# A change to a kernel

A Trainium2 kernel in raw Bass for eight cores. Each change is traced through the code before it is run; then its result is given, and at the end why.

## The inputs

From the reference program:

~~~python
kernel_name = 'mk_flamingo_gated_d2_seqx_r4_2a418d'
~~~

The reference program's inputs, by name, type and shape, before any split over the cores:

~~~text
x: float32 [8, 100, 256]
ctx_768: float32 [8, 361, 192]
mask_BxS2_bk0: bool [8, 361]
g_xattn: float32 [2]
g_ffn: float32 [2]
L0_xattn_Wq: float32 [256, 512]
L0_xattn_Wk: float32 [192, 512]
L0_xattn_Wv: float32 [192, 512]
L0_xattn_Wo: float32 [512, 256]
L0_xattn_bo: float32 [256]
L0_ffn_wf: float32 [256, 256]
L0_ffn_uf: float32 [256, 256]
L0_ffn_bf: float32 [256]
L0_ffn_wi: float32 [256, 256]
L0_ffn_ui: float32 [256, 256]
L0_ffn_bi: float32 [256]
L0_ffn_wc: float32 [256, 256]
L0_ffn_uc: float32 [256, 256]
L0_ffn_bc: float32 [256]
L0_ffn_wo: float32 [256, 256]
L0_ffn_uo: float32 [256, 256]
L0_ffn_bo: float32 [256]
L0_ffn_in_c: float32 [256]
L1_xattn_ln_x_g: float32 [192]
L1_xattn_ln_x_b: float32 [192]
L1_xattn_ln_l_g: float32 [256]
L1_xattn_ln_l_b: float32 [256]
L1_xattn_qn_g: float32 [64]
L1_xattn_kn_g: float32 [64]
L1_xattn_Wq: float32 [256, 256]
L1_xattn_Wkv: float32 [512, 192]
L1_xattn_Wlkv: float32 [512, 256]
L1_xattn_Wo: float32 [256, 256]
L1_xattn_bo: float32 [256]
L1_ffn_router_w: float32 [32, 256]
L1_ffn_router_bias: float32 [32]
L1_ffn_gate_w: float32 [32, 128, 256]
L1_ffn_up_w: float32 [32, 128, 256]
L1_ffn_down_w: float32 [32, 256, 128]
L1_ffn_sgate_w: float32 [512, 256]
L1_ffn_sup_w: float32 [512, 256]
L1_ffn_sdown_w: float32 [256, 512]
~~~

## The kernel

This version passes the check below. Parts that the changes do not touch are left out, as marked.

~~~python
import concourse.bass as bass
from concourse import mybir
from contextlib import ExitStack
NCORES = 8
NB = 8
S = 100
D = 256
KD = D // 128
C = 192
CR = C - 128
L = 361
LE = L + 1
LT = 3
LP = LT * 128
# ... lines 15 to 17 left out
DH = 64
I0 = H0 * DH
I1 = H1 * DH
# ... lines 21 to 32 left out
class Jobs:
    def __init__(self, first, ring, last, seq):
        self.banks = first + [ring[n % len(ring)] for n in range(len(seq) - len(first) - len(last))] + last
        self.at, self.count, self.high = {}, {}, {}
# ... lines 37 to 39 left out
        for n, (key, kind) in enumerate(seq):
# ... lines 41 to 48 left out
    def bank(self, key):
# ... lines 50 to 55 left out
        at = self.at[key]
        same = [n for n in range(at) if self.banks[n] is self.banks[at]]
        return self.left[same[-1]] if same else None
def build(nc, x, consts_in, ctx, ctx_t, mask, rows, w0, wo0, wffn, wlat, wctx, wo1, wrt, wmoe, ident_in, out):
    F = mybir.dt.float32
# ... lines 61 to 65 left out
    with ExitStack() as stack, ExitStack() as early, ExitStack() as late:
        def sb(name, shape, dt=F, where=stack):
            return where.enter_context(nc.sbuf_tensor(name, shape, dt))
        def sem(name):
            return stack.enter_context(nc.semaphore(name))
# ... lines 71 to 109 left out
        Wlat = sb("Wlat", [128, KD, 3 * I1])
        Wctx = sb("Wctx", [128, 2, 2 * I1])
# ... lines 112 to 114 left out
        V1 = sb("V1", [128, LT + 1, I1])
        scratch = sb("scratch", [128, D])
        bnc = sb("bnc", [128, LT, 6])
        mvc = sb("mvc", [128, LT, 2])
        rstdc = sb("rstdc", [128, LT])
        ssk = sb("ssk", [128, LT * H1])
        rk = sb("rk", [128, LT * H1])
# ... lines 122 to 125 left out
        raw_k, raw_v, raw_q = (w_raw[0][:, i * KD * I0:(i + 1) * KD * I0] for i in range(3))
# ... lines 127 to 130 left out
        ctok = in_slot1(0, LT * C, LT)
        cval = in_slot1(LT * C, 2 * LP, 2)
        kraw = in_slot1(LT * C + 2 * LP, LT * I1, LT)
        ksq = in_slot1(LT * C + 2 * LP + LT * I1, LT * I1, LT)
# ... lines 135 to 145 left out
        v0 = sb("v0", [128, 2, LT, I0], F, early)
# ... lines 147 to 160 left out
        o1T = sb("o1T", [128, KD, S], F, late)
        yT = sb("yT", [128, KD, S], F, late)
        logit = sb("logit", [S, NE], F, late)
        prob = sb("prob", [S, NE + 8], F, late)
        rest = sb("rest", [S, NE + 8], F, late)
        top = sb("top", [S, 8], F, late)
        w_tok = sb("w_tok", [S, NE], F, late)
        lmax = sb("lmax", [S, 1], F, late)
        lsum = sb("lsum", [S, 1], F, late)
        lrec = sb("lrec", [S, 1], F, late)
        sil = sb("sil", [128, 2, GROUP * S], F, late)
        hid = PTs
        late.close()
        bank = [stack.enter_context(nc.psum_tensor(f"bank{i}", [128, 512], F)) for i in range(8)]
        SLOT = [0] + list(range(2, NGROUPS)) + [1]
        def part(g, p):
            return w_raw[SLOT[g]][:, p * PART:(p + 1) * PART]
        names = ["ld_x", "ld_xrest", "ld_small", "ld_wv", "ld_wo", "ld_ctok", "ld_l1", "ld_wf", "ld_mask", "stored",
                 "init",
                 "link",
                 "plink",
                 "tanh_g", "whi", "zeroed", "biased", "k_split", "q_split", "wv_split", "wo_split", "ct_high", "ct_split",
                 "st0", "rs0", "xn0", "st1", "rs1", "xn1",
                 "j1", "e1a", "e1v", "h1",
# ... lines 185 to 191 stand in the diff
        sems = {n: sem(n) for n in names}
# ... lines 193 to 199 stand in the diff
        ld_wk = [sem("ld_wk0"), sem("ld_wk1")]
        ld_wq = [sem("ld_wq0"), sem("ld_wq1")]
        ld_we = [sem(f"ld_we{g}") for g in range(NGROUPS)]
        def around0(p, place):
            b, c = divmod(p, H0 // 2)
            n = b + 1
            first = [[("v", b, 2)], [("xt", n), ("wo", b - 1)], [("v", n, 0), ("x1", b - 1)], [("k", n, 1)]]
            if b % 2 == 0:
                second = [[("k", b, 2), ("q", b, 1)], [("k", b, 3), ("gc", b - 2)], [("k", n, 0), ("gf", b - 1)]]
            else:
                second = [[("k", b, 2), ("gc", b - 2)], [("k", b, 3), ("k", n, 0)], [("q", n, 0), ("gf", b - 1)]]
            if b == 0:
                first[1].append(second[1].pop(0))
            second.append([("v", n, 1), ("gi", b - 1), ("ot", b)])
# ... lines 214 to 221 stand in the diff
        AFTER0 = [("gc", NB - 2), ("kt", 0), ("kt", 1), ("wo", NB - 1), ("kt", 2)] + [(n, NB - 1) for n in ("x1", "gf", "gi", "gc")]
        def left_by(key):
            if key[0] == "v":
                return "dve" if key[2] == LT - 1 else "act"
            if key[0] in ("wo", "ct"):
                return "dve"
            return "act" if key[0] in ("ot", "x1", "gf", "gi", "gc", "kv", "kt") else "both"
        J1 = Jobs([bank[i] for i in (4, 5, 0, 1, 6)], [bank[1], bank[6], bank[0]], [bank[i] for i in (4, 5, 3)],
                  [(key, left_by(key)) for key in BEFORE0 + FIRST0 + [k for p in range(HEADS0 // 2) for i in range(2) for k in around0(p, i)] + AFTER0])
        SBANK = [bank[2], bank[3]]
        AHEAD = len(SBANK)
        SB1 = [bank[2], bank[3], bank[0], bank[1]]
        PB1 = [bank[4], bank[5], bank[6], bank[7]]
        ZT, YT = [bank[5], bank[7]], [bank[1], bank[3]]
        OB1, WB1 = [bank[2], bank[5]], [bank[0], bank[1], bank[3], bank[4]]
        GATE, UP, DOWN = [bank[4], bank[5]], [bank[6], bank[7]], [bank[0], bank[1], bank[2], bank[3]]
        SUMS = 1 + NE
        block = stack.enter_context(nc.Block())
        @block.sync
        def _(sp):
            def load_ct(b):
                s = b % 2
                if b >= 2:
# ... lines 245 to 253 left out
            load_half(raw_k, 0, 0, ld_wk)
            load_half(raw_q, 2, 0, ld_wq)
            for i in range(2):
                sp.dma_start(raw_v[:, i * HALF:(i + 1) * HALF], w0[1, i]).then_inc(ld_wv, 16)
            load_half(raw_k, 0, 1, ld_wk)
            load_half(raw_q, 2, 1, ld_wq)
# ... lines 260 to 268 left out
            sp.dma_start(raw_k, wo0).then_inc(ld_wo, 16)
            sp.dma_start(ctok, chunks(ctx, LT)).then_inc(ld_ctok, 16)
# ... lines 271 to 276 left out
            sp.wait_ge(wv_split, 1)
# ... lines 278 to 285 left out
            sp.wait_ge(j1, J1.done(("kt", LT - 1)))
            sp.wait_ge(vcd, LT)
# ... lines 288 to 292 left out
        def _(pool):
# ... lines 294 to 319 left out
                    pool.tensor_scalar(dst, src, ownb[0:width, 0:1], None, ALU.mult).then_inc(done, 1)
                else:
                    n = 1
                    for size in src.shape[1:]:
                        n *= size
                    part = scratch[0:width, 0:n]
                    if len(src.shape) == 3:
                        part = chunks(part, KD)
                    own_result(pool.tensor_scalar(part, src, ownb[0:width, b:b + 1], None, ALU.mult))
                    pool.wait_ge(done, b)
                    pool.tensor_tensor(dst, dst, part, ALU.add).then_inc(done, 1)
                    pool.wait_ge(done, b + 1)
            def choose_x(b):
                pool.wait_ge(e1v, J1.emptied(("wo", b))[1])
                choose(Xo[:, :], X[:, b, :], b, own_x)
            def choose_t(b):
                pool.wait_ge(e1a, J1.emptied(("x1", b))[1])
                choose(xT2o[:, :, :], xT2[:, b % 2, :, :], b, own_t)
            power0(0)
            power0(1)
            pool.wait_ge(whi, 4)
            src = chunks(raw_v, KD)
            own_result(pool.tensor_tensor(Wkv0L[:, 1, :], src[:, 0, :], W0H[:, 1, 0, :].bitcast(F), ALU.subtract))
# ... lines 343 to 348 stand in the diff
            wide = raw_k
            halves = [t[:, :, :].rearrange("p k n -> p (k n)") for t in Wo0]
            own_result(pool.tensor_tensor(halves[0], wide, unit[:, 0:1].broadcast_to(list(wide.shape)), ALU.mult))
            pool.tensor_tensor(halves[1], wide, halves[0].bitcast(F), ALU.subtract).then_inc(wo_split, 1)
            pool.wait_ge(ld_small, 16 * 4)
            for b in range(NB):
                ahead = b % 2 == 0 and b + 2 < NB
                if b:
                    power1(b - 1)
                if ahead:
                    power0(b + 2)
                if b == 1:
                    pool.wait_ge(cst, 1)
                    power(rstdc[:, :], mvc[:, :, 1], LT).then_inc(crs, 1)
                if ahead:
                    power0(b + 3)
                if b:
                    choose_x(b - 1)
                    choose_t(b - 1)
                if b == 2:
                    pool.wait_ge(ld_mask, 16)
                    pool.memset(maskb[:, L:LP], -BIG).then_inc(mask_set, 1)
                    pool.memset(maskb[:, LP:NK1], 0.0).then_inc(mask_set, 1)
                    pool.tensor_scalar(maskb[:, 0:L], mask8[:, :], BIG, -BIG, ALU.mult, ALU.add).then_inc(mask_set, 1)
                if b == NB - 1:
                    pool.wait_ge(kss, 1)
                    own_result(power(rk[:, :], ssk[:, :], LT * H1))
                    view = kraw.rearrange("p t (h d) -> p t h d", d=DH)
                    for i in range(LT):
# ... lines 378 to 382 left out
            pool.wait_ge(st2, 1)
            power(RS[:, 2, 0:1], MV[:, 2, 0, 1:2], 1).then_inc(rs2, 1)
            for i in range(2):
                part = slice(i * H1, (i + 1) * H1)
                pool.wait_ge(qss, i + 1)
                power(rq[:, part], ssq[:, part], H1).then_inc(rqd, 1)
# ... lines 389 to 391 left out
        def _(pe):
# ... lines 393 to 406 left out
            def turn(g):
# ... lines 408 to 410 left out
                for i in range(LT):
                    m = pe.transpose(bank[4 + g % 2][:, i * S:(i + 1) * S], P[:, g % 3, i * 128:(i + 1) * 128], ident[0:S, 0:S])
                m.then_inc(ptd, 1)
            def values0(p):
                b, c = divmod(p, H0 // 2)
                if c == 0:
                    for i in range(LT):
# ... lines 418 to 422 left out
                for i, k in enumerate((128, 128, LR)):
                    for e in range(2):
                        h = 2 * c + e
                        m = pe.matmul(bank[7][e * DH:(e + 1) * DH, c * S:(c + 1) * S], v0[0:k, b % 2, i, h * DH:(h + 1) * DH],
                                      PTs[0:k, e, i * S:(i + 1) * S], start=i == 0, stop=i == LT - 1)
                        if i == LT - 1:
                            m.then_inc(pvd, 1)
            def score0(p):
# ... lines 431 to 439 left out
                for n, (i, j) in enumerate(((0, 0), (0, 1), (1, 0))):
# ... lines 441 to 449 left out
            def gates_of_cell(key):
                name, b = key
                g, dst = {"gf": WF_, "gi": WI_, "gc": WC_}[name], J1.bank(key)
# ... lines 453 to 472 left out
            def beside(key):
                name, b = key[0:2]
                empty(key)
                dst = J1.bank(key)
# ... lines 477 to 496 left out
                elif name == "v":
                    i = key[2]
                    n = min(128, L - i * 128)
                    if b == 0:
                        pe.wait_ge(wv_split, 1)
# ... lines 502 to 516 left out
                elif name == "ot":
# ... lines 518 to 527 left out
                        pe.wait_ge(ld_wf, 16)
                    emptied(("x1", b))
                    pe.wait_ge(celld, b + 1)
                    m = gates(dst, b, WF_)
                elif name == "gi":
                    m = gates(dst, b, WI_)
                elif name == "gc":
                    m = gates(dst, b, WC_)
                elif name == "ct":
                    pe.wait_ge(cnd, 1)
                    for k, r in ((0, 128), (1, CR)):
                        m = pe.transpose(dst[0:r, k * 128:(k + 1) * 128], ctok[:, b, k * 128:k * 128 + r], ident[:, :])
                elif name == "kv":
                    if b == 0:
                        pe.wait_ge(ld_l1, 64)
                    emptied(("ct", b))
                    for k, r in ((0, 128), (1, CR)):
                        m = pe.matmul(dst[:, 0:I1], cval[0:r, k, b * 128:(b + 1) * 128], Wctx[0:r, k, 0:I1], start=k == 0, stop=k == 1)
                elif name == "kt":
                    pe.wait_ge(knd, LT)
                    for k in range(KD):
                        m = pe.transpose(dst[:, k * 128:(k + 1) * 128], kraw[:, b, k * 128:(k + 1) * 128], ident[:, :])
                m.then_inc(j1, 1)
            def keep_busy(n):
# ... lines 552 to 561 stand in the diff
            emptied(("k", 0, 0))
            emptied(("xt", 0))
            pe.wait_ge(init, 4)
            for p in range(HEADS0 // 2):
                turn(2 * p)
                turn(2 * p + 1)
                for key in around0(p, 0):
                    beside(key)
                if p + 1 < HEADS0 // 2:
                    score0(p + 1)
                values0(p)
                for key in around0(p, 1):
                    beside(key)
            def keep_warm(n, free):
                for i in range(n):
                    pe.matmul(free[0:S, :], ident[:, 0:S], WF[:, 0, :, :], start=True, stop=True)
            for key in AFTER0:
                if key == ("x1", NB - 1):
                    pt_wait(HEADS0 - 2)
                    pt_wait(HEADS0 - 1)
                    pe.wait_ge(expd, HEADS0)
                    pe.wait_ge(celld, NB)
                    for last in AFTER0[-3:]:
                        gates_of_cell(last)
                beside(key)
            pe.wait_ge(expd, HEADS0)
            hx = bank[2][0:S, 0:D]
            pe.matmul(hx, twos[:, :], bo_row[:, :], start=True, stop=False)
            pe.wait_ge(own_t, NB)
            for k in range(KD):
                pe.matmul(hx, xT2o[:, k, :], WF[:, WO_, k, :], start=False, stop=False)
# ... lines 593 to 613 stand in the diff
                return m
            pe.wait_ge(z2d, 1)
            turn_to(ZT, zN).then_inc(ztd, 1)
            pe.wait_ge(thd, 1)
            mask_to(0)
            mask_to(1)
            pe.wait_ge(zt_v, 1)
            pe.wait_ge(zt_a, 1)
            def of_latents(dst, lo):
                for k in range(KD):
                    m = pe.matmul(dst[0:S, 0:I1], zT[:, k, :], Wlat[:, k, lo:lo + I1], start=k == 0, stop=k == KD - 1)
                return m
# ... lines 626 to 632 stand in the diff
                    m = pe.matmul(bank[6][:, i * S:(i + 1) * S], Wlat[:, k, i * 128:(i + 1) * 128], zT[:, k, :], start=k == 0, stop=k == KD - 1)
            m.then_inc(qtd, 1)
            of_latents(bank[7], 0).then_inc(qkd, 1)
            def score1(h, lo, n):
                o = DH * (h % 2)
                return pe.matmul(SB1[h][0:S, lo:lo + n], qT1[o:o + DH, h // 2, :], kT1[o:o + DH, h // 2, lo:lo + n], start=False, stop=lo > 0)
            pe.wait_ge(qt_a, 1)
            score1(0, 0, LP)
            score1(1, 0, LP)
            pe.wait_ge(qknd, 1)
            turn_rows(bank[4][:, I1:512], qkn[:, 0:I1], KD).then_inc(qktd, 1)
            score1(2, 0, LP)
            score1(3, 0, LP)
            pe.wait_ge(kt_a, 1)
# ... lines 647 to 663 stand in the diff
                                      start=i == 0, stop=i == 3)
                        if i == 3:
                            m.then_inc(pvd1, 1)
            def out1(c):
                pe.wait_ge(ot_a, c + 1)
# ... lines 669 to 677 stand in the diff
            turn_to(YT, zN).then_inc(ytd, 1)
            pe.wait_ge(yt_v, 1)
            pe.wait_ge(yt_a, 1)
            for k in range(KD):
                m = pe.matmul(bank[2][0:S, 0:NE], yT[:, k, :], Wrt[:, k, :], start=k == 0, stop=k == KD - 1)
            m.then_inc(logd, 1)
            def gate_up(g):
                pe.wait_ge(ld_we[g], 16)
                for p, (dst, ready, left) in enumerate(((GATE[g % 2], gate_d, sild), (UP[g % 2], up_d, hidd))):
                    w = part(g, p)
                    if g >= 2:
                        pe.wait_ge(left, g - 1)
                    for e in range(GROUP):
                        for k in range(KD):
                            at = (k * GROUP + e) * 128
                            m = pe.matmul(dst[:, e * S:(e + 1) * S], w[:, at:at + 128], yT[:, k, :], start=k == 0, stop=k == KD - 1)
                    m.then_inc(ready, 1)
            def down(g):
                w = part(g, 2)
                pe.wait_ge(hidd, g + 1)
                shared = g == NGROUPS - 1
                for e in range(GROUP):
                    if g and not (shared and e):
                        pe.wait_ge(summed, (g - 1) * GROUP + e + 1)
# ... lines 702 to 706 left out
            pe.wait_ge(pt1_a, 2)
            pe.wait_ge(pt1_v, 2)
# ... lines 709 to 715 left out
        def _(act):
            def job(key):
                act.wait_ge(j1, J1.done(key))
            def copy(dst, src, scale=1.0):
                return act.activation(dst, src, ACT.Copy, scale=scale)
            def high(dst, src):
                act.activation(dst, src, ACT.Copy).then_inc(whi, 1)
            def high_half(g, slot, i, loaded):
                act.wait_ge(loaded[i], 16)
                high(W0H[:, g, :, i * 256:(i + 1) * 256], half_of(slot, i))
            def high_ct(b):
# ... lines 727 to 729 left out
                copy(cTs[0][:, s, :, :], cT[:, s, :, :]).then_inc(ct_high, 1)
# ... lines 731 to 736 left out
            def turned(g):
# ... lines 738 to 740 left out
                copy(PTs[:, g % 2, 0:LT * S], bank[4 + g % 2][:, 0:LT * S]).then_inc(pt_a, 1)
            def out_high(b):
                act.wait_ge(normed, b + 1)
                copy(oTh[:, b % 2, :, :], chunks(oT0[:, :], 4)).then_inc(oth, 1)
            def beside(key):
                name, b = key[0:2]
                s = b % 2
                src = J1.bank(key)
                if left_by(key) == "dve":
                    return
                job(key)
                if name == "xt":
                    copy(xnT0[0][:, :, :], chunks(src[:, 0:4 * S], KD)).then_inc(h1, 1)
                elif name == "x1":
                    if b >= 2:
                        act.wait_ge(own_t, b - 1)
                    copy(xT2[:, s, :, :], chunks(src[:, 0:KD * S], KD), 2.0).then_inc(e1a, 1)
                elif name == "k":
                    if key[2] == 0 and b >= 2:
                        act.wait_ge(scored, H0 * (b - 1))
                    copy(kT0[0][:, s, key[2], :], src[:, 0:LE]).then_inc(h1, 1)
                elif name == "v":
                    if key[2] == 0 and b >= 2:
                        act.wait_ge(pvd, H0 * (b - 1))
                    copy(v0[:, s, key[2], :], src[:, :]).then_inc(e1a, 1)
                elif name == "q":
                    i = key[2] * 2
                    copy(qT0[0][:, b // 2 % 2, i:i + 2, :], chunks(src[:, 0:4 * S], 2), DH ** -0.5).then_inc(h1, 1)
                elif name == "ot":
                    copy(inverse_t[:, :], src[:, 0:4 * S]).then_inc(e1a, 1)
                elif name == "gf":
                    if b == 0:
                        act.wait_ge(biased, 1)
                    for i in range(KD):
                        m = act.activation(gate_fi[:, i, :], src[:, i * S:(i + 1) * S], ACT.Tanh, bias=half_bias[:, i:i + 1], scale=0.25)
                    m.then_inc(e1a, 1)
                elif name == "gi":
                    for i in range(KD):
                        m = act.activation(gate_fi[:, KD + i, :], src[:, i * S:(i + 1) * S], ACT.Tanh, bias=half_bias[:, KD + i:KD + i + 1], scale=0.25)
                    m.then_inc(e1a, 1)
                elif name == "gc":
                    for i in range(KD):
                        m = act.activation(gate_c[:, i, :], src[:, i * S:(i + 1) * S], ACT.Tanh, bias=colv[:, BC + i:BC + i + 1], scale=0.5)
                    m.then_inc(e1a, 1)
                elif name == "kv":
                    copy(kraw[:, b, :], src[:, 0:I1])
# ... lines 787 to 796 stand in the diff
                    act.wait_ge(ld_wv, 32)
# ... lines 798 to 809 stand in the diff
                b, c = divmod(p, H0 // 2)
                turned(2 * p)
                if p and p % (H0 // 2) == 0:
                    out_high(p // (H0 // 2) - 1)
                for key in around0(p, 0):
                    beside(key)
                if p + 1 < HEADS0 // 2:
                    exps(2 * p + 2)
                    exps(2 * p + 3)
                for key in around0(p, 1):
                    beside(key)
                if c == 2 and b + 2 < NB:
                    high_ct(b + 2)
            out_high(NB - 1)
            for key in AFTER0:
                beside(key)
            act.wait_ge(hx_done, 1)
# ... lines 827 to 834 stand in the diff
            act.wait_ge(qkd, 1)
            act.activation(sqs[:, 0:I1], bank[4][0:S, 0:I1], ACT.Square).then_inc(sqd, 1)
            act.wait_ge(qtd, 1)
            act.activation(qT1[:, :, :], chunks(bank[6][:, 0:KD * S], KD), ACT.Identity, scale=qk_gain[:, 0:1]).then_inc(qt_a, 1)
            act.wait_ge(qkd, 2)
            act.activation(sqs[:, I1:2 * I1], bank[7][0:S, 0:I1], ACT.Square).then_inc(sqd, 1)
            act.wait_ge(qktd, 1)
            copy(kT1[:, :, LP:NK1], chunks(bank[4][:, I1:I1 + KD * S], KD)).then_inc(kt_a, 1)
            def exps1(h):
                g = HEADS0 + h
                act.wait_ge(maxed1, h + 1)
                act.activation(P1[h][:, 0:NK1], SB1[h][0:S, 0:NK1], ACT.Exp, bias=nmax[:, g:g + 1], scale=rq[:, H1 + h:H1 + h + 1],
                               accum_out=esum[:, g:g + 1]).then_inc(expd1, 1)
            exps1(0)
            act.wait_ge(vd, 1)
            copy(V1[0:S, LT, :], bank[5][0:S, 0:I1]).then_inc(v_a, 1)
            for h in range(1, H1):
                exps1(h)
            for h in (1, 2):
                act.wait_ge(ptd1, h + 1)
                copy(PT1[h], PB1[h][:, 0:4 * S]).then_inc(pt1_a, 1)
            for c in range(2):
                act.wait_ge(pvd1, 2 * c + 2)
                copy(o1T[:, c, :], OB1[c][:, 0:S]).then_inc(ot_a, 1)
            act.wait_ge(ytd, 1)
            copy(yT[:, 1, :], YT[1][:, 0:S]).then_inc(yt_a, 1)
# ... lines 861 to 870 left out
        def _(dve):
# ... lines 872 to 895 left out
            def low_half_k(i, n):
                cols = slice(i * 256, (i + 1) * 256)
                src = half_of(raw_k, i)
                dve.wait_ge(whi, n)
                dve.tensor_tensor(Wkv0L[:, 0, cols], src[:, 0, :], W0H[:, 0, 0, cols].bitcast(F), ALU.subtract)
                dve.tensor_tensor(W0H[CR:128, 0, 1, cols], src[CR:128, 1, :], W0H[CR:128, 0, 1, cols].bitcast(F), ALU.subtract).then_inc(k_split, 1)
            def low_half_q(i, n):
                cols = slice(i * 256, (i + 1) * 256)
                low_part(Wq0L[:, :, cols], half_of(raw_q, i), W0H[:, 2, :, cols], n, q_split)
# ... lines 905 to 909 left out
            def put_bias(b):
                dve.wait_ge(xn0, b + 1)
                own_result(dve.tensor_tensor(X[:, b, :], X[:, b, :], bob[:, 0, :], ALU.add))
# ... lines 913 to 915 left out
            def turned(g):
# ... lines 917 to 919 left out
                dve.tensor_copy(PTs[:, g % 2, 0:LT * S], bank[4 + g % 2][:, 0:LT * S]).then_inc(pt_v, 1)
# ... lines 921 to 926 left out
            def beside(key):
                name, b = key[0:2]
                s = b % 2
                src = J1.bank(key)
                if left_by(key) == "act":
                    return
                if name == "xt":
                    low(key, xnT0[1][:, :, :], chunks(src[:, 0:4 * S], KD), xnT0[0][:, :, :]).then_inc(e1v, 1)
                elif name == "k":
                    c = key[2]
                    low(key, kT0[1][:, s, c, :], src[:, 0:LE], kT0[0][:, s, c, :]).then_inc(e1v, 1)
                elif name == "v":
                    job(key)
                    dve.tensor_copy(v0[0:LR, s, LT - 1, :], src[0:LR, :]).then_inc(e1v, 1)
                elif name == "q":
                    i = key[2] * 2
                    dve.wait_ge(h1, J1.high[key])
                    dve.scalar_tensor_tensor(out=qT0[1][:, b // 2 % 2, i:i + 2, :].rearrange("p k n -> p (k n)"), in0=src[:, 0:4 * S],
                                             scalar=DH ** -0.5, in1=qT0[0][:, b // 2 % 2, i:i + 2, :].bitcast(F).rearrange("p k n -> p (k n)"),
                                             op0=ALU.mult, op1=ALU.subtract).then_inc(e1v, 1)
                elif name == "wo":
                    job(key)
                    dve.scalar_tensor_tensor(out=X[:, b, :], in0=src[0:S, 0:D], scalar=gains[0:S, 0:1], in1=X[:, b, :],
                                             op0=ALU.mult, op1=ALU.add).then_inc(e1v, 1)
                    dve.wait_ge(e1v, J1.emptied(key)[1])
                elif name == "ct":
                    job(key)
                    for k, r in ((0, 128), (1, CR)):
                        m = dve.tensor_scalar(cval[0:r, k, b * 128:(b + 1) * 128], src[0:r, k * 128:(k + 1) * 128],
                                              colv[0:r, LNX_G + k:LNX_G + k + 1], colv[0:r, LNX_B + k:LNX_B + k + 1], ALU.mult, ALU.add)
                    m.then_inc(e1v, 1)
            def normalise(b):
                dve.wait_ge(e1a, J1.emptied(("ot", b))[1])
                dve.wait_ge(pvd, (b + 1) * H0)
                dve.tensor_tensor(oT0[:, :], bank[7][:, 0:4 * S], inverse_t[:, :], ALU.mult).then_inc(normed, 1)
            def out_low(b):
                dve.wait_ge(normed, b + 1)
                dve.wait_ge(oth, b + 1)
                dve.tensor_tensor(oTl[:, b % 2, :, :], chunks(oT0[:, :], 4), oTh[:, b % 2, :, :].bitcast(F), ALU.subtract).then_inc(otl, 1)
            def new_cell(t):
                s = t % 2
                dve.wait_ge(e1a, J1.emptied(("gc", t))[1])
                dve.wait_ge(celld, t + 1)
                dve.scalar_tensor_tensor(out=kept[:, :, :], in0=gate_fi[:, 0:KD, :], scalar=1.0, in1=cell2[:, s, :, :], op0=ALU.add, op1=ALU.mult)
                own_result(dve.scalar_tensor_tensor(out=entered[:, :, :], in0=gate_fi[:, KD:2 * KD, :], scalar=1.0, in1=gate_c[:, :, :],
                                                    op0=ALU.add, op1=ALU.mult))
                dve.scalar_tensor_tensor(out=cell2[:, 1 - s, :, :], in0=kept[:, :, :], scalar=0.5, in1=entered[:, :, :],
                                         op0=ALU.mult, op1=ALU.add).then_inc(celld, 1)
            def x1_norm(b):
                dve.wait_ge(rs1, b + 1)
                standardise(XN1[:, b % 2, :], X[:, b, :], 1, b).then_inc(xn1, 1)
            dve.wait_ge(ld_x, 32)
            for b in range(2):
                stats(X[:, b, :], 0, b, st0)
# ... lines 981 to 994 stand in the diff
                b, c = divmod(p, H0 // 2)
                ahead = b % 2 == 0 and b + 2 < NB
                turned(2 * p + 1)
                if c == 2 and b >= 2:
                    new_cell(b - 2)
                if c == 0 and b:
                    normalise(b - 1)
                if c == 3:
                    sums_inverted(b)
                for key in around0(p, 0):
# ... lines 1005 to 1012 stand in the diff
                if c == 1 and b:
                    stats(X[:, b - 1, :], 1, b - 1, st1)
                if p == 0:
                    dve.wait_ge(tanh_g, 1)
                    dve.tensor_scalar(half_bias[:, :], colv[:, BF:BF + 4], 0.5, None, ALU.mult).then_inc(biased, 1)
                    dve.tensor_scalar(qk_gain[:, :], colv[:, QN_G:QN_G + 1], colv[:, KN_G:KN_G + 1], DH ** -0.5, ALU.mult, ALU.mult)
                    dve.tensor_scalar(cell2[:, 0, :, :], colv[:, IN_C:IN_C + KD].unsqueeze(2).broadcast_to([128, KD, S]), 2.0, None, ALU.mult).then_inc(celld, 1)
                    dve.tensor_scalar(bob[:, 1, :], bob[:, 1, :], gains[0:S, 1:2], None, ALU.mult)
                    own_result(dve.tensor_scalar(bob[:, 0, :], bob[:, 0, :], gains[0:S, 0:1], None, ALU.mult))
                for i, key in enumerate(around0(p, 1)):
# ... lines 1023 to 1031 stand in the diff
                        m = dve.bn_stats(bnc[:, i, :], ctok[:, i, :])
                    own_result(m)
                    for i in range(LT):
                        m = dve.bn_aggr(mvc[:, i, :], bnc[:, i, :])
                    own_result(m)
                    dve.tensor_scalar(mvc[:, :, 1], mvc[:, :, 1], 1e-5, None, ALU.add).then_inc(cst, 1)
                if c == 0 and b == 2:
                    dve.wait_ge(crs, 1)
                    for i in range(LT):
                        m = dve.tensor_scalar(ctok[:, i, :], ctok[:, i, :], mvc[:, i, 0:1], rstdc[:, i:i + 1], ALU.subtract, ALU.mult)
                    m.then_inc(cnd, 1)
                if c == 2 and b == NB - 1:
                    dve.wait_ge(e1a, J1.emptied(("kv", LT - 1))[1])
                    own_result(dve.tensor_reduce(ssk[:, :], ksq.rearrange("p t (h d) -> p t h d", d=DH), AX.X, ALU.add))
                    dve.tensor_scalar(ssk[:, :], ssk[:, :], 1.0 / DH, 1e-16, ALU.mult, ALU.max).then_inc(kss, 1)
                if c in (1, 2) and ahead:
                    n = b + 1 + c
                    dve.wait_ge(ld_xrest, 16)
                    stats(X[:, n, :], 0, n, st0)
                if c >= 2 and ahead:
                    n = b + c
                    dve.wait_ge(rs0, n + 1)
                    standardise(XN0[:, n % 2, :], X[:, n, :], 0, n).then_inc(xn0, 1)
                    put_bias(n)
                if c == 3 and b + 2 < NB:
                    low_ct(b + 2)
            normalise(NB - 1)
            out_low(NB - 1)
            for key in AFTER0:
                if key == ("wo", NB - 1):
                    new_cell(NB - 2)
                if key == ("x1", NB - 1):
                    stats(X[:, NB - 1, :], 1, NB - 1, st1)
                    x1_norm(NB - 1)
                beside(key)
            new_cell(NB - 1)
            dve.wait_ge(own_x, NB)
            dve.wait_ge(thd, 1)
            dve.memset(P1last[:, NK1:512], 0.0)
            own_result(dve.scalar_tensor_tensor(out=Xo[:, :], in0=th[:, :], scalar=gains[0:S, 2:3], in1=Xo[:, :], op0=ALU.mult, op1=ALU.add))
            stats(Xo[:, :], 2, 0, st2)
            dve.wait_ge(rs2, 1)
            standardise(zN[:, :], Xo[:, :], 2, 0).then_inc(z2d, 1)
            dve.wait_ge(z2d, 1)
            own_result(dve.tensor_tensor(Xo[:, :], Xo[:, :], bob[:, 1, :], ALU.add))
# ... lines 1077 to 1091 stand in the diff
                dve.wait_ge(scored1, h + 1)
                own_result(dve.tensor_reduce(nmax[:, g:g + 1], SB1[h][0:S, 0:NK1], AX.X, ALU.max, negate=True))
# ... lines 1094 to 1099 stand in the diff
            dve.wait_ge(ptd1, 4)
            dve.tensor_copy(PT1[3], PB1[3][:, 0:4 * S]).then_inc(pt1_v, 1)
            for h in range(H1):
                dve.wait_ge(wod1, h + 1)
                own_result(dve.scalar_tensor_tensor(out=Xo[:, :], in0=WB1[h][0:S, 0:D], scalar=esum[:, HEADS0 + h:HEADS0 + h + 1], in1=Xo[:, :],
                                                    op0=ALU.mult, op1=ALU.add))
            stats(Xo[:, :], 3, 0, st3)
            dve.wait_ge(rs3, 1)
            standardise(zN[:, :], Xo[:, :], 3, 0).then_inc(y3d, 1)
            dve.wait_ge(ytd, 1)
            dve.tensor_copy(yT[:, 0, :], YT[0][:, 0:S]).then_inc(yt_v, 1)
            def hidden(g):
                dve.wait_ge(sild, g + 1)
                dve.wait_ge(up_d, g + 1)
                if g >= 2:
                    dve.wait_ge(downd, (g - 1) * GROUP)
                dve.tensor_tensor(hid[:, g % 2, :], UP[g % 2][:, 0:GROUP * S], sil[:, g % 2, :], ALU.mult).then_inc(hidd, 1)
            def add_shared():
                dve.wait_ge(downd, SUMS)
                dve.wait_ge(summed, NE)
                dve.scalar_tensor_tensor(out=Xo[:, :], in0=DOWN[0][0:S, 0:D], scalar=gains[0:S, 3:4], in1=Xo[:, :],
                                         op0=ALU.mult, op1=ALU.add).then_inc(summed, 1)
            def add_expert(r):
                dve.wait_ge(downd, r + 1)
# ... lines 1124 to 1128 left out
            own_result(dve.tensor_tensor(logit[:, :], bank[2][0:S, 0:NE], rowb[0:S, 4:ROWS], ALU.add))
# ... lines 1130 to 1207 left out
~~~

## The check

Each version is built for the chip and then run in the instruction-level simulator with its race detector on. The run must end, and the outputs must be finite and agree with the reference within bounds. A version can fail by a data race, a semaphore race, a deadlock, NaN or inf, wrong values, a read of memory that it has not written, or a refusal by the build. The simulator fills memory that was never written with NaN and refuses most reads of bytes that still belong to an earlier tile.

## Change 1, to the kernel above

~~~diff
--- before.py
+++ after.py
@@ -185,7 +185,7 @@
                  "scored", "maxed", "expd", "ptd", "pt_a", "pt_v", "pvd", "recd", "normed", "oth", "otl",
                  "celld", "own_x", "own_t",
                  "cst", "crs", "cnd", "kss", "knd", "mask_set",
-                 "hx_done", "thd", "st2", "rs2", "z2d", "ztd", "zt_a", "zt_v", "qkd", "vd", "sqd", "qss", "rqd", "qknd", "qtd", "vcd", "vc_a",
+                 "hx_done", "thd", "st2", "rs2", "z2d", "ztd", "zt_a", "zt_v", "qkd", "vd", "sqd", "qss", "rqd", "qknd", "qtd", "vcd", "vc_a", "vc_v",
                  "qktd", "qt_a", "kt_a", "v_a", "scored1", "maxed1", "expd1", "ptd1", "pt1_a", "pt1_v", "pvd1", "ot_a", "wod1", "st3", "rs3", "y3d", "ytd", "yt_v", "yt_a",
                  "logd", "lsub", "lexp", "w_done",
                  "gate_d", "up_d", "sild", "hidd", "downd", "summed"]
@@ -193,7 +193,7 @@
         (ld_x, ld_xrest, ld_small, ld_wv, ld_wo, ld_ctok, ld_l1, ld_wf, ld_mask, stored, init, link, plink,
          tanh_g, whi, zeroed, biased, k_split, q_split, wv_split, wo_split, ct_high, ct_split, st0, rs0, xn0, st1, rs1, xn1, j1, e1a, e1v, h1,
          scored, maxed, expd, ptd, pt_a, pt_v, pvd, recd, normed, oth, otl, celld, own_x, own_t, cst, crs, cnd, kss, knd, mask_set,
-         hx_done, thd, st2, rs2, z2d, ztd, zt_a, zt_v, qkd, vd, sqd, qss, rqd, qknd, qtd, vcd, vc_a, qktd, qt_a, kt_a, v_a,
+         hx_done, thd, st2, rs2, z2d, ztd, zt_a, zt_v, qkd, vd, sqd, qss, rqd, qknd, qtd, vcd, vc_a, vc_v, qktd, qt_a, kt_a, v_a,
          scored1, maxed1, expd1, ptd1, pt1_a, pt1_v, pvd1, ot_a, wod1, st3, rs3, y3d, ytd, yt_v, yt_a,
          logd, lsub, lexp, w_done, gate_d, up_d, sild, hidd, downd, summed) = (sems[n] for n in names)
         ld_ct = [sem("ld_ct0"), sem("ld_ct1")]
@@ -214,8 +214,10 @@
             keys = [key for key in (second if place else first)[c] if 0 <= key[1] < NB and (key[0] not in ("xt", "q") or key[1] % 2 == 0)]
             if place == 1 and c < LT and b == 3:
                 keys.append(("ct", c))
+            if b == NB - 1 and c == 3:
+                return [("gi", b - 1)] if place == 0 else [("ot", b)]
             if place == 1 and b == NB - 1:
-                keys += [[("kv", 0)], [("kv", 1), ("kv", 2)], [], []][c]
+                keys += [[("kv", 0)], [("kv", 1), ("kv", 2)], []][c]
             return keys
         BEFORE0 = [("xt", 0), ("k", 0, 0), ("q", 0, 0)]
         FIRST0 = [("k", 0, 1), ("v", 0, 0), ("v", 0, 1)]
@@ -343,6 +345,7 @@
             pool.tensor_tensor(W0H[CR:128, 1, 1, :], src[CR:128, 1, :], W0H[CR:128, 1, 1, :].bitcast(F), ALU.subtract).then_inc(wv_split, 1)
             pool.wait_ge(whi, 6)
             pool.wait_ge(q_split, 1)
+            pool.wait_ge(wv_split, 1)
             pool.tensor_tensor(Wq0L[:, :, 256:512], half_of(raw_q, 1), W0H[:, 2, :, 256:512].bitcast(F), ALU.subtract).then_inc(q_split, 1)
             split_ct1()
             pool.wait_ge(ld_wo, 16)
@@ -552,10 +555,10 @@
                 for i in range(n):
                     pe.matmul(bank[3][0:S, :], P[:, 0, 0:S], P[:, 1, :], start=True, stop=True)
             pe.wait_ge(zeroed, 1)
-            keep_busy(3)
-            for key, n in zip(BEFORE0, (3, 0, 1)):
+            keep_busy(5)
+            for key in BEFORE0:
                 beside(key)
-                keep_busy(n)
+            keep_busy(1)
             score0(0)
             for key in FIRST0:
                 beside(key)
@@ -593,21 +596,19 @@
             def mask_to(h):
                 pe.matmul(SB1[h][0:S, 0:NK1], onesb[:, :], maskb[:, :], start=True, stop=False)
             def context_values(i):
-                dst = (bank[6], bank[6], bank[4])[i][:, i % 2 * I1:(i % 2 + 1) * I1]
+                dst = (bank[6], bank[6], bank[7])[i][:, i % 2 * I1:(i % 2 + 1) * I1]
                 for k, r in ((0, 128), (1, CR)):
                     m = pe.matmul(dst, cval[0:r, k, i * 128:(i + 1) * 128], Wctx[0:r, k, I1:2 * I1], start=k == 0, stop=k == 1)
                 m.then_inc(vcd, 1)
-            pe.wait_ge(mask_set, 3)
-            mask_to(2)
-            mask_to(3)
-            context_values(0)
             pe.wait_ge(celld, NB + 1)
             for k in range(KD):
                 m = pe.matmul(hx, cell2[:, NB % 2, k, :], WF[:, UO_, k, :], start=False, stop=k == KD - 1)
             m.then_inc(hx_done, 1)
+            context_values(0)
             context_values(1)
-            context_values(2)
-            keep_warm(1, bank[5])
+            pe.wait_ge(mask_set, 3)
+            mask_to(2)
+            mask_to(3)
             def turn_to(dsts, src):
                 for k, dst in enumerate(dsts):
                     m = pe.transpose(dst[:, 0:S], src[:, k * 128:(k + 1) * 128], ident[0:S, 0:S])
@@ -626,7 +627,7 @@
             pe.wait_ge(normed, NB)
             pt_wait(HEADS0 - 2)
             pt_wait(HEADS0 - 1)
-            pe.wait_ge(vc_a, 2)
+            pe.wait_ge(vc_a, 1)
             of_latents(bank[4], I1).then_inc(qkd, 1)
             for i in range(KD):
                 for k in range(KD):
@@ -647,17 +648,19 @@
             for h in range(H1):
                 score1(h, LP, S).then_inc(scored1, 1)
             of_latents(bank[5], 2 * I1).then_inc(vd, 1)
+            context_values(2)
             for h in range(H1):
                 pe.wait_ge(expd1, h + 1)
                 if h == 1:
                     pe.wait_ge(v_a, 1)
+                if h == 3:
+                    pe.wait_ge(vc_v, 1)
                 for i in range(4):
                     m = pe.transpose(PB1[h][:, i * S:(i + 1) * S], P1[h][:, i * 128:(i + 1) * 128], ident[0:S, 0:S])
                 m.then_inc(ptd1, 1)
-            def values1(c):
-                pe.wait_ge(pt1_v, c + 1)
-                pe.wait_ge(pt1_a, c + 1)
-                for i, k in enumerate((128, 128, 128, S)):
+            def values1(c, steps):
+                for i in steps:
+                    k = (128, 128, 128, S)[i]
                     for e in range(2):
                         h = 2 * c + e
                         m = pe.matmul(OB1[c][e * DH:(e + 1) * DH, 0:S], V1[0:k, i, h * DH:(h + 1) * DH], PT1[h][0:k, i * S:(i + 1) * S],
@@ -669,9 +672,14 @@
                 for h in (2 * c, 2 * c + 1):
                     o = DH * (h % 2)
                     pe.matmul(WB1[h][0:S, 0:D], o1T[o:o + DH, c, :], Wo1[o:o + DH, c, :], start=True, stop=True).then_inc(wod1, 1)
-            values1(0)
-            values1(1)
+            pe.wait_ge(pt1_v, 1)
+            pe.wait_ge(pt1_a, 1)
+            values1(0, range(4))
+            pe.wait_ge(pt1_a, 2)
+            pe.wait_ge(pt1_v, 2)
+            values1(1, range(2))
             out1(0)
+            values1(1, range(2, 4))
             out1(1)
             keep_warm(3, bank[6])
             pe.wait_ge(y3d, 1)
@@ -787,10 +795,10 @@
                     act.activation(ksq[:, b, :], src[:, 0:I1], ACT.Square).then_inc(e1a, 1)
                 elif name == "kt":
                     copy(kT1[:, :, b * 128:(b + 1) * 128], chunks(src[:, 0:D], KD)).then_inc(e1a, 1)
-            beside(BEFORE0[0])
             act.wait_ge(ld_ct[0], 16)
             high(cTs[0][:, 0, :, :], cT[:, 0, :, :])
             high_half(0, raw_k, 0, ld_wk)
+            beside(BEFORE0[0])
             high_half(2, raw_q, 0, ld_wq)
             for key in BEFORE0[1:]:
                 if key == ("q", 0, 0):
@@ -798,12 +806,12 @@
                     high(W0H[:, 1, :, :], chunks(raw_v, KD))
                 beside(key)
             act.wait_ge(init, 4)
+            high_half(0, raw_k, 1, ld_wk)
+            high_half(2, raw_q, 1, ld_wq)
             for g in range(AHEAD):
                 exps(g)
             for key in FIRST0:
                 beside(key)
-            high_half(0, raw_k, 1, ld_wk)
-            high_half(2, raw_q, 1, ld_wq)
             act.wait_ge(ld_small, 16 * 4)
             act.activation(gains[:, :], rowb[:, 0:4], ACT.Tanh).then_inc(tanh_g, 1)
             for p in range(HEADS0 // 2):
@@ -827,8 +835,6 @@
             act.activation(th[:, :], bank[2][0:S, 0:D], ACT.Tanh, scale=0.5).then_inc(thd, 1)
             act.wait_ge(vcd, 2)
             copy(V1[:, 0:2, :], chunks(bank[6][:, :], 2)).then_inc(vc_a, 1)
-            act.wait_ge(vcd, 3)
-            copy(V1[:, 2, :], bank[4][:, 0:I1]).then_inc(vc_a, 1)
             act.wait_ge(ztd, 1)
             act.activation(zT[:, 1, :], ZT[1][:, 0:S], ACT.Identity, bias=colv[:, LNL_B + 1:LNL_B + 2],
                            scale=colv[:, LNL_G + 1:LNL_G + 2]).then_inc(zt_a, 1)
@@ -981,14 +987,15 @@
             for b in range(2):
                 dve.wait_ge(rs0, b + 1)
                 standardise(XN0[:, b, :], X[:, b, :], 0, b).then_inc(xn0, 1)
-            beside(BEFORE0[0])
             low_part(cTs[1][:, 0, :, :], cT[:, 0, :, :], cTs[0][:, 0, :, :], 1, ct_split)
             low_half_k(0, 2)
+            beside(BEFORE0[0])
             low_half_q(0, 3)
             for key in BEFORE0[1:]:
                 beside(key)
             for g in range(AHEAD):
                 maximum(g)
+            low_half_k(1, 5)
             for key in FIRST0:
                 beside(key)
             for p in range(HEADS0 // 2):
@@ -1005,8 +1012,6 @@
                     beside(key)
                 if c == 0 and b:
                     out_low(b - 1)
-                if p == 0:
-                    low_half_k(1, 5)
                 if p + 1 < HEADS0 // 2:
                     maximum(2 * p + 2)
                     maximum(2 * p + 3)
@@ -1023,9 +1028,8 @@
                     beside(key)
                     if c == 1 and b and i == 0:
                         x1_norm(b - 1)
-                if c == 2 and b == 0:
-                    put_bias(0)
-                    put_bias(1)
+                if b == 1 and c in (0, 2):
+                    put_bias(c // 2)
                 if c == 0 and b == 1:
                     dve.wait_ge(ld_ctok, 16)
                     for i in range(LT):
@@ -1077,15 +1081,17 @@
             dve.wait_ge(ztd, 1)
             dve.tensor_scalar(zT[:, 0, :], ZT[0][:, 0:S], colv[:, LNL_G:LNL_G + 1], colv[:, LNL_B:LNL_B + 1], ALU.mult, ALU.add).then_inc(zt_v, 1)
             heads = dict(d=DH)
-            for i in range(2):
+            def square_sums(i):
                 part = slice(i * H1, (i + 1) * H1)
                 dve.wait_ge(sqd, i + 1)
                 own_result(dve.tensor_reduce(ssq[:, part], sqs[:, i * I1:(i + 1) * I1].rearrange("p (h d) -> p h d", **heads), AX.X, ALU.add))
                 dve.tensor_scalar(ssq[:, part], ssq[:, part], 1.0 / DH, 1e-16, ALU.mult, ALU.max).then_inc(qss, 1)
+            square_sums(0)
             dve.wait_ge(rqd, 1)
             dve.wait_ge(qkd, 1)
             dve.tensor_tensor(qkn[:, 0:I1].rearrange("p (h d) -> p h d", **heads), bank[4][0:S, 0:I1].rearrange("p (h d) -> p h d", **heads),
                               rq[:, 0:H1].unsqueeze(2).broadcast_to([S, H1, DH]), ALU.mult).then_inc(qknd, 1)
+            square_sums(1)
             dve.wait_ge(rqd, 2)
             for h in range(H1):
                 g = HEADS0 + h
@@ -1094,6 +1100,8 @@
                 dve.tensor_tensor(nmax[:, g:g + 1], nmax[:, g:g + 1], rq[:, H1 + h:H1 + h + 1], ALU.mult).then_inc(maxed1, 1)
             dve.wait_ge(ptd1, 1)
             dve.tensor_copy(PT1[0], PB1[0][:, 0:4 * S]).then_inc(pt1_v, 1)
+            dve.wait_ge(vcd, LT)
+            dve.tensor_copy(V1[:, 2, :], bank[7][:, 0:I1]).then_inc(vc_v, 1)
             dve.wait_ge(expd1, H1)
             own_result(dve.reciprocal(esum[:, HEADS0:HEADS0 + H1], esum[:, HEADS0:HEADS0 + H1]))
             own_result(dve.tensor_scalar(esum[:, HEADS0:HEADS0 + H1], esum[:, HEADS0:HEADS0 + H1], gains[0:S, 1:2], None, ALU.mult))
~~~

### Trace

1. Hunks in order.
 - `vc_v` joins the name list and the unpacking tuple.
 - `around0` for b = 7, c = 3 returns `gi(6)` at place 0 and `ot(7)` at place 1; the `kv` list loses its fourth entry.
 - Pool gains `wait_ge(wv_split, 1)`.
 - PE warm-up on bank 3 changes counts.
 - `context_values(2)` goes to bank 7 and moves after the score matmuls. `context_values(0)` and `mask_to(2)`, `mask_to(3)` move after `hx_done`, and one `keep_warm` on bank 5 goes.
 - PE waits `vc_a` 1 instead of 2, and waits `vc_v` at h = 3.
 - `values1` is split into steps.
 - ACT: `xt` goes after two `high` calls, the second weight halves go before `exps`, and the V1 slot 2 copy is dropped.
 - DVE: `xt` and `low_half_k(1, 5)` move, `put_bias` goes to b = 1, `square_sums` is split, and the V1 slot 2 copy is added.

2. Names. The list reads `"vcd", "vc_a", "vc_v"` then `"qktd"`; the tuple reads `vcd, vc_a, vc_v, qktd`. The positions agree, so every later name still gets its own semaphore.

3. `around0`. At b = 7, c = 3, the old place 0 had only `("k", 8, 1)`, which the filter drops. The old place 1 was `("v", 8, 1)` (dropped), `gi(6)`, `ot(7)`. The job sequence is therefore still gi, ot, and the bank assignment of `Jobs` does not shift. The `kv` list is indexed only by c = 0, 1, 2, because c = 3 returns earlier. Can ACT overwrite the second half of `gate_fi` before `new_cell(5)` has read it? The `gf(6)` job at c = 2 carries `pe.wait_ge(celld, b + 1)` with b = 6, so celld reached 7: the initial increment and cells 0 to 5. `gi(6)` comes later on PE, and ACT waits for its job. `ot(7)` still follows `sums_inverted(7)`, which DVE issues ahead of place 0.

4. `whi` order on ACT after the move: cTs 1, k half 0 2, q half 0 3, v 4, k half 1 5, q half 1 6. DVE asks 1, 2, 3 and 5; Pool asks 4 and 6. These numbers are unchanged. Does the earlier `high_half(0, raw_k, 1, ld_wk)` block anything cyclically? It waits only on a load that sync issues in its opening run. The printed loads there stand without compute waits; the body of `load_half` is left out. DVE runs `maximum(0)` and `maximum(1)`, then waits whi 5, which ACT supplies before its own `exps` wait. No loop forms.

5. `xt` on ACT and DVE moves on both sides alike. DVE takes whi 1 and 2, which ACT supplies before `xt`; then `low` waits h1 from ACT's `xt`. The h1 order xt, k00, q00, k01 stays, so `J1.high` counts hold. Pool's added wait is on its own preceding instruction's `wv_split`, which completes without help from what follows.

6. `keep_busy` writes bank 3 from P. The last call still precedes `score0(0)`, as the old `n = 1` did. The Trainium skill's TensorE page states that matmuls start and complete in program order, so a semaphore from a score implies the warm-up has finished.

7. `put_bias`. X row 0 must have its bias before `stats` for x1. `put_bias(0)` runs at b = 1, c = 0; `("wo", 0)` is at b = 1, c = 1 place 0, followed by `stats(X[:, 0, :], 1, ...)`. `put_bias(1)` runs at b = 1, c = 2, while `("wo", 1)` is at b = 2, c = 1. `bob[:, 0, :]` is scaled at p = 0 under `own_result`. Rows 2 to 7 keep their old call. Each row is still biased once.

8. Context and mask order on PE. Bank 6 for values 0 and 1 was already written after `own_t` reached NB; it is now written later still. Their operands `cval` and `Wctx` were waited for by the `kv` jobs, so moving the `mask_set` wait behind them loses nothing. Banks 0 and 1 get their masks before the first `score1(2, ...)`. `celld` reaching NB + 1 depends on gates already issued, so hx cannot wait on a moved item. The dropped `keep_warm` had no increment.

9. Bank 6 then receives the transposed q product. PE waits `vc_a` 1, the copy of both chunks of bank 6. Bank 4 no longer holds context values, so dropping the second `vc_a` count removes no guard. Its earlier `gf(7)` content was read before `celld` NB + 1.

10. Bank 7, the riskiest. Its writers in order, up to the h = 3 transposes, are `values0`, `turn_to(ZT)`, `of_latents(bank[7], 0)`, `context_values(2)` and those transposes.
 - Can `context_values(2)` hit the Square that reads `bank[7][0:S, 0:I1]`? PE has passed `pe.wait_ge(kt_a, 1)`, and ACT increments kt_a on the copy after that Square. The Trainium skill's PSUM page describes the ScalarE queue as strict FIFO, so the Square is behind it.
 - No printed DVE read of the q product in bank 7 exists; q's norm comes through `sqs`.
 - DVE's new copy waits `vcd` LT = 3, whose third increment is `context_values(2)`.
 - The h = 3 transposes write `PB1[3]`, bank 7, after `pe.wait_ge(vc_v, 1)`.

11. Could that wait loop? DVE's copy needs ptd1 1, given at h = 0, and vcd 3, given before the h loop. Before that, DVE needs scored1, also earlier on PE. DVE increments `vc_v` ahead of its `expd1` H1 wait, and ACT's exponentials do not need vc_v. It advances. The sync wait on vcd LT only moves later; the loads behind it are left out, though the slot-1 group is read far later under `ld_we`.

12. V1 slot 2 is fp32 with 128 rows on both sides, which VectorE may read from PSUM and write to SBUF. `values1` reads it after the h = 3 wait on vc_v. Slots 0 and 1 are covered by vc_a, slot 3 by v_a.

13. `square_sums`. DVE runs sum 0, waits rqd 1, forms `qkn`, then runs sum 1. Pool's first rqd needs only qss 1. PE issues the first three latent products without needing qknd, and ACT's second Square needs qtd and qkd 2 only. `qkn` reads bank 4 after sqd 1, so ACT's bank 4 Square is done; PE's later write there waits qknd.

14. `values1`. `values1(0)` needs PT1[0] (pt1_v 1) and PT1[1] (pt1_a 1); `values1(1)` needs PT1[2] and PT1[3], both counts 2. The group left open in bank 5 after steps 0 and 1 stands while `out1(0)` writes banks 0 and 1; no first matmul touches bank 5 between, so its bits remain. Its two heads sit on partitions 0–63 and 64–127, distinct quadrants. pvd1 reaches 2 from `values1(0)` alone and 4 after steps 2 and 3, matching ACT's `2 * c + 2`. ACT reads bank 2 while PE works on bank 5.

15. Forecast: no place fails on the printed lines. The riskiest new access is `context_values(2)` into bank 7, closed by `pe.wait_ge(kt_a, 1)` before it and `pe.wait_ge(vc_v, 1)` after it. What remains is hidden waits in left-out lines; a pass is expected.

Verdict before the run: it passes the check (chance of passing: 85 in 100).

### Result

The version passed the check. It also gave the right result on a Trainium2 chip.

## Why change 1 passed

A near version failed with a data race:

~~~text
RaceCondition: Serialization hazard (Pool instruction with Q7 core 0 reading SBUF partitions 64-79 then Pool instruction with Q7 core 4 reading SBUF partitions 64-79): the earlier instruction is Pool instruction #13 and engine Pool is only synchronized with Pool instructions through #12 when the current instruction issues; two Q7 cores both reading, or both writing, the same 16 SBUF partitions at the same time can corrupt data and hang the Pool engine (seen on trn2 hardware). Make the Pool engine wait for the earlier instruction's completion before it issues the current one.
Earlier instruction:
[cut]
~~~

From that version to this one:

~~~diff
--- before.py
+++ after.py
@@ -346,4 +346,5 @@
             pool.wait_ge(whi, 6)
             pool.wait_ge(q_split, 1)
+            pool.wait_ge(wv_split, 1)
             pool.tensor_tensor(Wq0L[:, :, 256:512], half_of(raw_q, 1), W0H[:, 2, :, 256:512].bitcast(F), ALU.subtract).then_inc(q_split, 1)
             split_ct1()
~~~

The place most easily broken is Pool's weight splitting. `pool.tensor_tensor(W0H[CR:128, 1, 1, :], src[CR:128, 1, :], ...)` starts at partition CR = 192 - 128 = 64. By the settled rule the Q7 cores are counted from the operand's start partition, so its core 0 works on partitions 64-79. The next Pool compute instruction, `pool.tensor_tensor(Wq0L[:, :, 256:512], ...)`, starts at 0, so its core 4 works on the same 64-79.

Between them the near version has only `pool.wait_ge(whi, 6)` and `pool.wait_ge(q_split, 1)`. `whi` is incremented by ACT and that first `q_split` by DVE; after the moves of this change, neither shows that Pool's earlier instruction has finished. The message names this shape: core 0, then core 4, on 64-79, with Pool synchronized only through the instruction before. The pair's text is cut, but the one line that differs waits on the count that the `W0H[CR:128, 1, 1, :]` subtraction increments, and it removes the fault, so instruction #13 is that subtraction.

This version adds `pool.wait_ge(wv_split, 1)`, the count which that subtraction itself increments on completion, so the second starts only afterwards. The rule comes from the message; the Trainium skill's GPSIMD page agrees that consecutive Pool instructions are no barrier between cores. Of the other moves, `context_values(2)` into bank 7 is held by `kt_a` and `vc_v`.

The trace in hindsight. The forecast was right, but the trace missed the risk that the near version exposes. Step 5 noted the added wait "is on its own preceding instruction's `wv_split`" and closed it only against deadlock, never asking why Pool must wait for itself: start partition 64 against 0. Step 4 counts `whi` rightly but misses what the move took away: before, ACT gave `whi` 6 only after `FIRST0`, whose `("v", 0, 0)` job PE issues after `pe.wait_ge(wv_split, 1)`, so Pool's wait for `whi` 6 also covered its own subtraction; with the second halves ahead of `FIRST0` it does not.

Step 10's "The riskiest" and step 15's choice of bank 7 misplace the danger; the line the near run shows to be needed is the `wv_split` wait. Steps 10, 11, 12 and 14, recounted, hold: `vcd` 3, `vc_v` 1, `pvd1` 2 and 4.

Steps 4 and 11 rest partly on left-out lines, the body of `load_half` and the sync loads after `vcd`; the pass settles for the simulator, and this chip run, that nothing hangs there.

To carry over. When consecutive Pool compute instructions have operands starting at different partitions, such as 64 then 0, check that Pool waits on the earlier one's own completion count or has an explicit drain between them; waits on other engines' semaphores supply that order only where those engines have waited for that count first, directly or through another engine, and a reorder can remove that.
